# A change to a kernel

A Trainium2 kernel in raw Bass. Each change is traced through the code before it is run; then its result is given, and at the end why.

## The inputs

From the reference program:

~~~python
kernel_name = 'mk_pixart_resid_d1_seqx_r4_c5c29e'
~~~

The reference program's inputs, by name, type and shape:

~~~text
x: float32 [8, 256, 512]
ctx_2048: float32 [8, 256, 512]
itok_B_779_1933: int32 [8]
L0_ffn_gate_w: float32 [512, 8]
L0_ffn_w1: float32 [8, 512, 2048]
L0_ffn_b1: float32 [8, 2048]
L0_ffn_w2: float32 [8, 2048, 512]
L0_ffn_b2: float32 [8, 512]
L0_ffn_wd: float32 [8, 512, 32]
L0_ffn_wu: float32 [8, 32, 512]
L0_ffn_sw1: float32 [512, 2048]
L0_ffn_sb1: float32 [2048]
L0_ffn_sw2: float32 [2048, 512]
L0_ffn_sb2: float32 [512]
L0_ffn_swd: float32 [512, 32]
L0_ffn_swu: float32 [32, 512]
~~~

## The kernel

This version passes the check below. Parts that the changes do not touch are left out, as marked.

~~~python
from contextlib import ExitStack
import concourse.bass as bass
from concourse import mybir
import itertools
import numpy as np
F32 = mybir.dt.float32
BF16 = mybir.dt.bfloat16
I32 = mybir.dt.int32
ALU = mybir.AluOpType
ACT = mybir.ActivationFunctionType
X_AXIS = mybir.AxisListType.X
P = 128
B, C, L = 8, 256, 512
T, D = B * C, L
HEADS, HD = 8, 32
GROUPS = T // P
GH = P // HD
QT = L // P
UNITS = GH * QT
SCALE = 1.0 / (64 ** 0.5 * float(np.log(20)))
EPS = 1e-5
E, TOPK, RANK = 8, 2, 32
F = 4 * D
CAP = int(T * 1.25 / E)
SLOTS = TOPK * CAP
CH = SLOTS // P
KB, FB = D // P, F // P
PASS = 256
FIRST = [0, *range(1, GROUPS, PASS // P), GROUPS]
PASSES = len(FIRST) - 1
DROPPED = 1 << 14
STACK = 6
WIDE = RANK * 3
RANK_TILES = P // RANK
RANK_COLS = SLOTS // RANK_TILES
NX, NS = 4, 4
NPH = 8
NST = 3
WINDOWS = GROUPS // 2
SUMMED = [2, *range(4, GROUPS)]
EARLY = 8
LATE = 8
PREP = 3
ONES = 3
PARTS = [0, 10, 14, GROUPS]
MOST = max(b - a for a, b in zip(PARTS, PARTS[1:]))
ROWS = T + SLOTS
HP = P // TOPK
def over(stream):
    return next(stream, "over") == "over"
def groups_of(p):
    return range(FIRST[p], FIRST[p + 1])
def pass_of(g):
    p = (g + 1) // 2
    return p, (g - FIRST[p]) * P
def work_order():
    plan = []
    def add(*unit):
        plan.append(unit)
    def prepare(g):
        for name, gaps in (("stats", 1), ("aggr", 1), ("rstd", 4), ("norm", 1), ("x_hi", 2), ("x_lo", 1), ("c_lo", 1), ("bounce", 1)):
            add(name, g)
            for _ in range(gaps):
                yield
    def value_step(g, t):
        for k in (1,) if g in SUMMED else range(2):
            add("values", g, t, k)
    def average(g):
        for k in range(3):
            add("den", g, k)
            yield
        add("attn", g)
        yield
        add("resid", g)
        yield
    def norm2(g):
        for name, gaps in (("stats2", 1), ("aggr2", 1), ("rstd2", 4), ("norm2", 1)):
            add(name, g)
            for _ in range(gaps):
                yield
    def rows2(g):
        for name in ("x2_hi", "x2_lo"):
            add(name, g)
            yield
# ... lines 85 to 101 left out
    def max_rows(g):
        add("rows", g)
        for h in range(GH):
            yield
            add("row", g, h)
    def scores(first, last):
        for n in range(first, last):
            g, i = divmod(n, UNITS)
            add("score", g, i % GH * QT + i // GH if g == 0 else i)
            yield
    def shared_up(p):
        add("rank", p)
        yield
        for fb in range(FB):
            add("up", p, fb)
            yield
    def shared_down(p, c):
        for fb in range(FB):
            add("down", p, c, fb)
            if fb == FB - 1:
                add("y", p, c)
            yield
    def route(part):
        for k in range(19 + PARTS[part + 1] - PARTS[part]):
            add("route", part, k)
            yield
        for _ in range((4, 12, 24)[part]):
            yield
        add("place", part)
        for k in range(10):
            add("slot", part, k)
            yield
    def scatter(part):
        for g in range(PARTS[part], PARTS[part + 1]):
            for k in range(TOPK):
                add("scatter", g, k)
                for _ in range(1 if part == len(PARTS) - 2 else 2):
                    yield
    def one_of(streams, n=1):
        for _ in range(n):
            while streams and over(streams[0]):
                streams.pop(0)
    sums = []
    def ready_sums(done):
        while sums and sums[0][0] <= done:
            add("sum", *sums.pop(0)[1])
# ... lines 148 to 213 left out
        def next_scores():
            for _ in scores((a + 2) * UNITS + EARLY, (a + 3) * UNITS):
                yield
            add("parts", a + 2)
            for _ in scores((a + 3) * UNITS, (a + 4) * UNITS - LATE):
                yield
        score, rows = (next_scores(), max_rows(a + 2)) if more else (iter(()), iter(()))
# ... lines 221 to 266 left out
    def beside(*streams):
        streams = list(streams)
        while streams:
            streams = [s for s in streams if not over(s)]
            yield
    pieces, left_over, fourth = [], [], [prepare(3)]
    QUARTERS = (4, 8, 13, 18, 23, 28)
    def split_quarter(n):
        add("w_split", n)
        pieces.extend((n, a) for a in range(4))
    def low_piece():
        if pieces:
            add("w_lo", *pieces.pop(0))
# ... lines 280 to 335 left out
    def turn_slots(e):
        for c in range(CH):
            add("turn_x", e, c)
            for _ in range(6):
                yield
    def first_weights():
        add("wd", 0)
        for q in range(4):
            for _ in range(2 if q < 3 else 14):
                yield
            add("e_split", q)
            if q == 0:
                for c in range(CH):
                    add("turn_x", 0, c)
    def last_downs():
        for p in range(PASSES - 2, PASSES):
            for c in range(len(groups_of(p))):
                yield from shared_down(p, c)
# ... lines 354 to 360 left out
        for fb in range(FB):
# ... lines 362 to 380 left out
    for fb in range(FB):
        add("e_last", fb)
        if fb % 2 and fb // 2 < CH - 1:
            add("e_y", E - 1, fb // 2)
    add("e_y", E - 1, CH - 1)
    return plan
def blocks(e):
    return CH - 1 if e == E - 1 else CH
def build(nc, x, ctx_in, itok, gate_w, w1, b1, w2, b2, wd, wu, sw1, sb1, sw2, sb2, swd, swu, out):
    stack = ExitStack()
    with stack:
        def sb(name, shape, dt):
            return stack.enter_context(nc.sbuf_tensor(name, shape, dt))
        def sem(name):
            return stack.enter_context(nc.semaphore(name))
        mm, tr = nc.tensor.matmul, nc.tensor.transpose
        dv, ac, gp = nc.vector, nc.scalar, nc.gpsimd
        x_rows = x.rearrange("b c l -> (b c) l")
        ctx_rows = ctx_in.rearrange("b c l -> (b c) l")
        parts_dram = nc.dram_tensor("split_parts", [2, 4, P, L], BF16, kind="Internal").ap()
        xn_rows = nc.dram_tensor("normed_rows", [ROWS, 2 * D], BF16, kind="Internal").ap()
        table = nc.dram_tensor("slot_table", [E * SLOTS, 2], I32, kind="Internal").ap()
# ... lines 403 to 406 left out
        wuf, wus = sb("wuf", [WIDE, D], F32), sb("wus", [P, D], BF16)
        hidden = sb("hidden", [P, 2 * FB * SLOTS], BF16)
        hh, hl = (hidden[:, k * FB * SLOTS:(k + 1) * FB * SLOTS].rearrange("p (f n) -> p f n", n=SLOTS) for k in range(2))
        hf = [sb(f"hf{i}", [P, SLOTS], F32) for i in range(2)]
        low = [sb(f"low{i}", [P, SLOTS], BF16) for i in range(2)]
# ... lines 412 to 415 left out
        before = sb("before", [P, P], BF16)
# ... lines 417 to 423 left out
        gate = sb("gate", [P, KB, E], F32)
        logits = sb("logits", [P, GROUPS, E], F32)
        slots = sb("slots", [P, E, CH, 2], I32)
        counts = sb("counts", [1, TOPK * E], I32)
        base = nc.sbuf_base
        offset = [base + (-base) % 64]
        limit = nc.sbuf_usable_end
        def at(name, shape, dt, size):
            n = size
            for s in shape[1:]:
                n *= s
            t = nc.alloc_sbuf_tensor_at(name, shape, dt, offset=offset[0])
            offset[0] += n + (-n) % 64
            if offset[0] > limit:
                raise ValueError(f"{name} ends at {offset[0]}, {limit} is the limit")
            return t
# ... lines 440 to 447 left out
        QS, KS = zip(*[[at(f"{n}{i}", [P, GH, L], BF16, 2) for n in ("QS", "KS")] for i in range(NS)])
        VT = [at(f"VT{i}", [P, L], F32, 4) for i in range(2)]
# ... lines 450 to 459 left out
        MS = at("MS", [P, UNITS, HD], BF16, 2)
# ... lines 461 to 485 left out
        empty = slots[:, :, :, :].rearrange("p e c two -> p (e c) two")
# ... lines 487 to 491 left out
        yT = at("yT", [P, KB, SLOTS], F32, 4)
# ... lines 493 to 495 left out
        PB = stack.enter_context(nc.psum_tensor("banks", [P, 8, 512], F32))
        def bank(i):
            return PB[:, i, :]
# ... lines 499 to 524 left out
        s_down, s_y = sem("s_down"), sem("s_y")
        s_yst = [sem(f"s_yst{i}") for i in range(3)]
# ... lines 527 to 531 left out
        s_iota, s_fill, s_zero, s_spare = sem("s_iota"), sem("s_fill"), sem("s_zero"), sem("s_spare")
        s_rsub, s_rexp, s_counted, s_place, s_chosen, s_entry = (
            sem(n) for n in ("s_rsub", "s_rexp", "s_counted", "s_place", "s_chosen", "s_entry"))
        s_counts = sem("s_counts")
        s_scatter, s_table, s_others = sem("s_scatter"), sem("s_table"), sem("s_others")
        s_gather = [sem(f"s_gather{c}") for c in range(CH)]
        s_turned = sem("s_turned")
        s_ytc, s_yt = sem("s_ytc"), sem("s_yt")
        CONSTANTS, FILLS = 9, NS + 3
        plan = work_order()
        nth, kinds = {}, {}
        for unit in plan:
# ... lines 544 to 546 left out
        for unit in plan:
# ... lines 548 to 567 left out
        for unit in plan:
# ... lines 569 to 583 left out
        def place_bank(part):
            return (shared_bank_of[shared_unit[first_place]], 2, 5)[part]
        def sum_no(g, t, j):
            return 6 * SUMMED.index(g) + 2 * max(t - 1, 0) + j + 1
        def up_no(p, fb):
            return p * FB + fb + 1
        def e_up_no(e, fb):
            return PASSES * FB + e * FB + fb + 1
        def down_no(p):
            return FIRST[p + 1]
        def e_down_no(e, d):
            return GROUPS + e * KB + d + 1
        def e_y_no(e, c):
            return GROUPS + e * CH + c + 1
        def yst_before(n, r):
            return 16 * ((n - r + 2) // 3)
        def low_no(e):
            return PASSES + e + 1
        def split_no(j):
            return 8 + j + 1
        def sync_program(sp):
            dma = nc.sync.dma_start
            def load_quarter(n):
                e, q = divmod(n, 8)
                src = (w1[e].rearrange("(k p) f -> p k f", p=P)[:, :, q * 512:q * 512 + 512] if q < 4
                       else w2[e].rearrange("(k p) d -> p k d", p=P)[:, (q - 4) * 4:(q - 4) * 4 + 4, :])
                dma(stage[n % NST][:, :].rearrange("p (a w) -> p a w", w=512), src).then_inc(s_stage[n % NST], 16)
            for unit in plan:
# ... lines 612 to 663 left out
                elif kind == "w_load":
                    n = unit[1]
                    w, q = (sw1, n) if n < 4 else (sw2, n - 4)
                    src = (w.rearrange("(k p) f -> p k f", p=P)[:, :, q * 512:q * 512 + 512] if n < 4
                           else w.rearrange("(k p) d -> p k d", p=P)[:, q * 4:q * 4 + 4, :])
                    dma(hstage[n].rearrange("p (a w) -> p a w", w=512), src).then_inc(s_hstage[n], 16)
                elif kind == "rank_load":
                    dma(wdf[:, :, :], swd.rearrange("(k p) r -> p k r", p=P)).then_inc(s_wd, 16)
                    for j in range(3):
                        dma(wuf[j * RANK:(j + 1) * RANK, :], swu).then_inc(s_wu, 16)
                elif kind == "wd" and unit[1] < E:
                    e = unit[1]
                    sp.wait_ge(s_wdc, nth[unit] - 1)
                    dma(wdf[:, :, :], wd[e].rearrange("(k p) r -> p k r", p=P)).then_inc(s_wd, 16)
                elif kind == "wu":
                    e = unit[1]
# ... lines 680 to 682 left out
                    else:
                        sp.wait_ge(s_wuc, nth[unit] - 1)
                        sp.wait_ge(s_down, down_no(PASSES - 1) if e == 0 else e_down_no(e - 1, KB - 1))
                        for j in range(3):
                            dma(wuf[j * RANK:(j + 1) * RANK, :], wu[e]).then_inc(s_wu, 16)
                    for j in range(3):
                        dma(wus[96 + j:97 + j, :], b2parts[e:e + 1, j, :]).then_inc(s_rankb, 16)
                elif kind == "resid":
                    g = unit[1]
                    sp.wait_ge(s_out, g + 1)
                    dma(out[P * g:P * g + P, :], xin[g % NX][:, :]).then_inc(s_x1st[g % NX], 16)
                elif kind == "x2_lo":
                    g = unit[1]
                    sp.wait_ge(s_x2r, g + 1)
                    dma(xn_rows[P * g:P * g + P, :], x2r[g % 2][:, :, :].rearrange("p a d -> p (a d)")).then_inc(s_x2st[g % 2], 16)
                elif kind == "start_routing":
                    sp.wait_ge(s_iota, 6)
                    dma(table.rearrange("(e p c) two -> p e (c two)", p=P, c=CH),
                        empty[:, :, :].rearrange("p (e c) two -> p e (c two)", e=E)).then_inc(s_fill, 16)
                elif kind == "spare_rows":
                    sp.wait_ge(s_zero, 1)
                    for c in range(CH):
                        rows = slice(T + c * P, T + c * P + P)
                        dma(xn_rows[rows, :], zrows).then_inc(s_spare, 16)
                        dma(out[rows, :], zrows.bitcast(F32)).then_inc(s_spare, 16)
                elif kind == "first_stages":
                    sp.wait_ge(s_exp, UNITS * (GROUPS - 1))
                    for n in range(NST):
                        load_quarter(n)
                elif kind == "experts":
                    sp.wait_ge(s_pv, GROUPS * QT)
                    sp.wait_ge(s_exp, GROUPS * UNITS)
                    sp.wait_ge(s_logit, GROUPS)
                    sp.wait_ge(s_xt, GROUPS)
                    sp.wait_ge(s_scatter, 16 * GROUPS * TOPK)
                    of_all = table.rearrange("(e p c) two -> p e (c two)", p=P, c=CH)
                    into = slots[:, :, :, :].rearrange("p e c two -> p e (c two)")
                    dma(into[:, 0:1, :], of_all[:, 0:1, :]).then_inc(s_table, 16)
                    dma(into[:, 1:E, :], of_all[:, 1:E, :]).then_inc(s_others, 16)
                elif kind == "turn_x":
                    _, e, c = unit
                    sp.wait_ge(s_gather[c], 16 * (e + 1))
                    if e >= 2 and c == 0:
                        sp.wait_ge(s_up, e_up_no(e - 2, FB - 1))
                    for a, turned in enumerate((eth[e % 2], etl[e % 2])):
                        dma(turned[:, :, c * P:c * P + P], xg[:, c, a * D:a * D + D], transpose=True).then_inc(s_turned, 16)
                elif kind == "e_split":
                    j = unit[1]
# ... lines 731 to 736 left out
            for r in range(3):
                sp.wait_ge(s_yst[r], yst_before(n, r))
            for r in range(NX):
                sp.wait_ge(s_x1st[r], 16 * (GROUPS // NX))
            for r in range(2):
                sp.wait_ge(s_x2st[r], 16 * (GROUPS // 2))
            sp.wait_ge(s_fill, 16)
            sp.wait_ge(s_spare, 16 * 2 * CH)
            sp.wait_ge(s_last, 16 * CH)
            sp.wait_ge(s_scatter, 16 * GROUPS * TOPK)
        def pool_program(pool):
            gp.memset(ident[:, :], 0.0).then_inc(s_pool, 1)
# ... lines 749 to 763 left out
            for unit in plan:
# ... lines 765 to 821 left out
                elif kind == "scatter":
# ... lines 823 to 825 left out
                    if k == 0 and g in PARTS:
                        pool.wait_ge(s_iota, 6)
                        pool.wait_ge(s_fill, 16)
                        pool.wait_ge(s_entry, PARTS.index(g) + 1)
                    gp.indirect_dma_start(out=table, out_offset=bass.IndirectOffsetOnAxis(ap=slot_of[:, g, k:k + 1], axis=0),
                                          in_=entry[:, g, k, :], in_offset=None, bounds_check=E * SLOTS - 1,
                                          oob_is_err=False).then_inc(s_scatter, 16)
                elif kind == "gather":
                    e = unit[1]
                    if e == 0:
                        pool.wait_ge(s_table, 16)
                        pool.wait_ge(s_spare, 16 * 2 * CH)
                        for r in range(2):
                            pool.wait_ge(s_x2st[r], 16 * (GROUPS // 2))
# ... lines 840 to 843 left out
                    else:
                        pool.wait_ge(s_others, 16)
                        pool.wait_ge(s_turned, 16 * 2 * CH * e)
                        pool.wait_ge(s_up, e_up_no(e - 1, 1))
                    for c in range(CH):
                        gp.indirect_dma_start(out=xg[:, c, :], out_offset=None, in_=xn_rows,
                                              in_offset=bass.IndirectOffsetOnAxis(ap=slots[:, e, c, 0:1], axis=0),
                                              bounds_check=ROWS - 1, oob_is_err=True).then_inc(s_gather[c], 16)
                elif kind == "e_y":
                    _, e, c = unit
                    n = e_y_no(e, c) - 1
                    if c == 0:
                        for r in range(3):
                            pool.wait_ge(s_yst[r], yst_before(n, r))
                    pool.wait_ge(s_y, n + 1)
                    rows, landed = (yout[n % 3], s_yst[n % 3]) if e < E - 1 else (last_rows[c], s_last)
                    gp.indirect_dma_start(out=out, out_offset=bass.IndirectOffsetOnAxis(ap=slots[:, e, c, 0:1], axis=0),
                                          in_=rows[:, :], in_offset=None, bounds_check=ROWS - 1, oob_is_err=True,
                                          compute_op=ALU.add).then_inc(landed, 16)
        def act_program(act):
            act.wait_ge(s_pool, CONSTANTS)
            for unit in plan:
                kind = unit[0]
                if kind == "x_hi" and unit[1] != 1 or kind == "k_hi":
# ... lines 868 to 872 left out
                    act.wait_ge(s_c[g % 2], 16 * (g // 2 + 1))
                    ac.activation(split[g % 2][:, 2, :], cin[g % 2][:, :], ACT.Copy).then_inc(s_khi, 1)
                    if g >= 2:
                        act.wait_ge(s_norm, g - 1)
                        ac.activation(split[g % 2][:, 0, :], xn[:, :], ACT.Copy).then_inc(s_xhi, 1)
                elif kind == "fills" and unit[1] == 0:
                    act.wait_ge(s_scale, 1)
                    ac.activation(scales[:, :], scale_f[:, :], ACT.Ln).then_inc(s_act, 1)
                elif kind == "scales":
                    ac.activation(zero[:, :], half[:, :], ACT.Exp, scale=0.0)
                elif kind == "turn_v":
                    g = unit[1]
                    act.wait_ge(s_vt, g + 1)
                    if g >= 2:
                        act.wait_ge(s_pv, QT * (g - 1))
                    ac.activation(VT[g % 2][:, :], bank(4), ACT.Copy).then_inc(s_vtc, 1)
                elif kind == "row":
                    _, g, h = unit
# ... lines 891 to 956 left out
                elif kind == "y":
# ... lines 958 to 962 left out
                    b = shared_bank_of["down", p, c]
                    ac.activation(yout[n % 3][:, :], bank(b), ACT.Copy, scale=0.2).then_inc(s_y, 1)
                elif kind == "route" and unit[2] == 2:
                    part = unit[1]
                    gs = slice(PARTS[part], PARTS[part + 1])
                    act.wait_ge(s_rsub, part + 1)
                    ac.activation(probs[:, gs, :], probs[:, gs, :], ACT.Exp).then_inc(s_rexp, 1)
                elif kind == "e_split":
                    j = unit[1]
                    e, q = divmod(j, 8)
                    act.wait_ge(s_stage[j % NST], 16 * (j // NST + 1))
                    if q < 4:
                        if q == 0:
                            act.wait_ge(s_up, up_no(PASSES - 1, FB - 1) if e == 0 else e_up_no(e - 1, FB - 1))
                        dst = w1h[:, :, q * 512:q * 512 + 512]
                    else:
                        if q == 4:
                            act.wait_ge(s_down, down_no(PASSES - 1) if e == 0 else e_down_no(e - 1, KB - 1))
                        dst = w2h[:, (q - 4) * 4:(q - 4) * 4 + 4, :]
                    ac.activation(dst, stage[j % NST][:, :].rearrange("p (a w) -> p a w", w=512), ACT.Copy).then_inc(s_whi, 1)
                elif kind == "e_rank":
                    e = unit[1]
                    act.wait_ge(s_rank, PASSES + e + 1)
                    act.wait_ge(s_low, low_no(e) - 1)
                    b0 = pair("e_rank", e, 0)
# ... lines 988 to 991 left out
                elif kind == "e_up":
                    _, e, fb = unit
                    n = e * FB + fb
                    act.wait_ge(s_up, e_up_no(e, fb))
                    act.wait_ge(s_hl, PASSES * FB + max(n - 1, 0))
                    b0 = pair("e_up", e, fb)
                    ac.activation(by_half(hf[n % 2][:, :]), PB[:, b0:b0 + 2, 0:CAP].rearrange("p j (c r) -> p j c r", r=HP), ACT.Gelu,
                                  bias=b1cols[:, e * FB + fb:e * FB + fb + 1]).then_inc(s_gelu, 1)
                elif kind == "e_down" and unit[3] == FB - 1:
                    _, e, d, _ = unit
                    act.wait_ge(s_down, e_down_no(e, d))
                    b0 = pair(kind, e, d)
                    n = blocks(e)
                    ac.activation(by_half(yT[:, d, 0:n * P]), PB[:, b0:b0 + 2, 0:n * HP].rearrange("p j (c r) -> p j c r", r=HP),
                                  ACT.Copy).then_inc(s_ytc, 1)
                elif kind == "e_y":
                    _, e, c = unit
                    n = e_y_no(e, c) - 1
                    act.wait_ge(s_yt, e * CH + c + 1)
                    if e < E - 1:
                        act.wait_ge(s_yst[n % 3], 16 * (n // 3))
                    elif c == 0:
                        act.wait_ge(s_wlo, 8 * E)
                    if e == 0 and c == 0:
                        act.wait_ge(s_table, 16)
                    ac.activation(yout[n % 3][:, :] if e < E - 1 else last_rows[c][:, :],
                                  bank(4 + (e * CH + c) % 2 if c < blocks(e) else 6), ACT.Copy,
                                  scale=slots[:, e, c, 1:2].bitcast(F32)).then_inc(s_y, 1)
        def half_of(ap, j=None):
            if j is None:
                return ap[:, 0:CAP].rearrange("p (c r) -> p c r", r=HP)
            return ap.rearrange("p (c r) -> p c r", r=P)[:, :, j * HP:j * HP + HP]
        def by_half(ap):
            return ap.rearrange("p (c j r) -> p j c r", j=TOPK, r=HP)
        def pair_no(kind, e, k):
            return e * (1 + FB + KB) + {"e_rank": 0, "e_up": 1, "e_down": 1 + FB}[kind] + k
        def pair(kind, e, k):
            return pair_no(kind, e, k) % 2 * 2
        def dve_program(dve):
            dve.wait_ge(s_pool, CONSTANTS)
            chain = 0
            def link(issued):
                nonlocal chain
                issued.then_inc(s_dve, 1)
                chain += 1
            for unit in plan:
# ... lines 1038 to 1051 left out
                elif kind in ("rstd", "rstd2"):
                    k = int(kind == "rstd2")
                    dve.wait_ge(s_dve, mark_stat)
                    dv.tensor_scalar(mv[:, k, 2:3], mv[:, k, 1:2], EPS, None, ALU.add).then_inc(s_eps2 if k else s_eps, 1)
                elif kind == "norm":
                    g = unit[1]
# ... lines 1058 to 1252 left out
                elif kind in ("route", "slot"):
# ... lines 1254 to 1257 left out
                    def wide(ap):
                        return ap[:, gs].unsqueeze(2).to_broadcast([P, n, E])
                    def over_groups(ap):
                        return ap.unsqueeze(1).to_broadcast([P, n, E])
# ... lines 1262 to 1313 left out
                    if k == 0:
                        dve.wait_ge(s_place, part + 1)
                        dv.tensor_tensor(ch, bank(place_bank(part))[:, 0:n_all], oh, ALU.mult).then_inc(s_chosen, 1)
                        if part == 2:
                            dv.tensor_scalar(counts[:, :], bank(5)[0:1, P:P + TOPK * E], float(CAP), 1.0,
                                             ALU.min, ALU.max).then_inc(s_counts, 1)
                        dve.wait_ge(s_chosen, part + 1)
                        continue
                    if k > 1:
                        dve.wait_ge(s_dve, chain)
# ... lines 1324 to 1342 left out
        def pe_program(pe):
            pe.wait_ge(s_pool, CONSTANTS)
            count_regs = [nc.tensor.alloc_register(f"count{k}") for k in range(TOPK * E)]
            rows_of = {}
            def slot_cols(e, j):
                return nc.tensor.shape_register(4 * (e % 2) + j)
            def bank_cols(e, j):
                return nc.tensor.shape_register(4 * (e % 2) + 2 + j)
            def shared_bank(unit):
                turn = shared_unit[first_place] if unit[0] == "place" else unit
                if turn == shared_unit[first_place] and turn == unit:
                    pe.wait_ge(s_chosen, 1)
                b, was = shared_bank_of[turn], shared_before[turn]
                if was is None:
                    pe.wait_ge(s_exp, UNITS * (2 if b > 5 else GROUPS))
                    if b > 5:
                        pe.wait_ge(s_max, 2 * UNITS + EARLY)
                elif was[0] == "rank":
                    pe.wait_ge(s_rgelu, was[1] + 1)
                elif was[0] == "up":
                    pe.wait_ge(s_gelu, up_no(was[1], was[2]))
                elif was[0] == "turn":
                    pe.wait_ge(s_logit, was[1] + 1)
                else:
                    pe.wait_ge(s_y, FIRST[was[1]] + was[2] + 1)
                return b
            def wait_for_pair(kind, e, k):
                n = pair_no(kind, e, k) - 2
                if n < 0:
                    return
                e, k = divmod(n, 1 + FB + KB)
                if k == 0:
                    pe.wait_ge(s_rgelu, PASSES + e + 1)
                elif k <= FB:
                    pe.wait_ge(s_gelu, e_up_no(e, k - 1))
                else:
                    pe.wait_ge(s_ytc, e * KB + k - FB)
            for unit in plan:
                kind = unit[0]
# ... lines 1382 to 1550 left out
                elif kind == "place":
# ... lines 1552 to 1566 left out
                    mm(bank(b)[:, 0:n_all], ones[:, :], earlier[:, first:last, :].rearrange("p g k -> p (g k)"),
                       start=False, stop=True).then_inc(s_place, 1)
                elif kind == "experts":
                    pe.wait_ge(s_pv, GROUPS * QT)
                    pe.wait_ge(s_exp, GROUPS * UNITS)
                    pe.wait_ge(s_logit, GROUPS)
                    pe.wait_ge(s_chosen, 3)
                    pe.wait_ge(s_counts, 1)
                    pe.wait_ge(s_den, GROUPS)
                    pe.wait_ge(s_attn, GROUPS)
                elif kind in ("e_rank", "e_up"):
# ... lines 1578 to 1581 left out
                    hi, lo = eth[e % 2], etl[e % 2]
                    k = 0
                    if kind == "e_rank" and e == 0:
                        pe.wait_ge(s_counts, 1)
                        nc.tensor.reg_load(count_regs, counts[0:1, :])
                    if kind == "e_rank":
                        for j in range(TOPK):
                            used = nc.tensor.snap(count_regs[j * E + e], min_val=1, max_val=CAP)
                            rows_of[j] = (used + (CH - 1)) * 205 >> 10
                            nc.tensor.move_shape([slot_cols(e, j), bank_cols(e, j)], [[(1, rows_of[j]), (P, CH)], [(1, rows_of[j]), (HP, CH)]])
                        pe.wait_ge(s_turned, 16 * 2 * CH * (e + 1))
                        pe.wait_ge(s_wdc, e + 2)
                        for weights, data in ((wdh, hi), (wdh, lo), (wdl, hi)):
# ... lines 1595 to 1600 left out
                    else:
# ... lines 1602 to 1605 left out
                        for weights, data in ((w1h, hi), (w1h, lo), (w1l, hi)):
                            for kb in range(KB):
                                k += 1
                                for j in range(TOPK):
                                    issued = mm(half_of(bank(b0 + j)).shape_from_register(bank_cols(e, j)),
                                                weights[:, kb, f0:f0 + P],
                                                half_of(data[:, kb, :], j).shape_from_register(slot_cols(e, j)),
                                                start=k == 1, stop=k == 3 * KB)
                        issued.then_inc(s_up, 1)
                elif kind == "e_down":
                    _, e, d, fb = unit
                    b0 = pair(kind, e, d)
                    rows = slice(d * P, d * P + P)
                    if fb == 0:
                        wait_for_pair(kind, e, d)
                        pe.wait_ge(s_low, low_no(e))
                        if d == 0 and blocks(e) < CH:
                            for j in range(TOPK):
                                nc.tensor.move_shape([slot_cols(e, j), bank_cols(e, j)],
                                                     [[(1, rows_of[j]), (P, blocks(e))], [(1, rows_of[j]), (HP, blocks(e))]])
                        if d == 0:
                            pe.wait_ge(s_wuc, e + 2)
                            pe.wait_ge(s_rankb, 48 * (e + 2))
                        for j in range(TOPK):
                            mm(half_of(bank(b0 + j)).shape_from_register(bank_cols(e, j)), wus[:, rows],
                               half_of(low[(PASSES + e) % 2][:, :], j).shape_from_register(slot_cols(e, j)), start=True, stop=False)
                    if d == 0:
                        pe.wait_ge(s_hl, e_up_no(e, fb))
                        if fb % 4 == 0:
                            pe.wait_ge(s_whi, split_no(8 * e + 4 + fb // 4))
                            pe.wait_ge(s_wlo, 8 * e + 4 + fb // 4 + 1)
                    for k, (w, a) in enumerate(((w2h, hh), (w2l, hh), (w2h, hl))):
                        for j in range(TOPK):
                            issued = mm(half_of(bank(b0 + j)).shape_from_register(bank_cols(e, j)), w[:, fb, rows],
                                        half_of(a[:, fb, :], j).shape_from_register(slot_cols(e, j)),
                                        start=False, stop=(fb, k) == (FB - 1, 2))
                    if fb == FB - 1:
                        issued.then_inc(s_down, 1)
                elif kind == "e_last":
                    fb = unit[1]
                    cols = slice((CH - 1) * P, CH * P)
                    if fb == 0:
                        mm(bank(6), low[(PASSES + E - 1) % 2][:, cols], wus[:, :], start=True, stop=False)
                    for k, (a, w) in enumerate(((hh, w2h), (hh, w2l), (hl, w2h))):
                        issued = mm(bank(6), a[:, fb, cols], w[:, fb, :], start=False, stop=(fb, k) == (FB - 1, 2))
                    if fb == FB - 1:
                        issued.then_inc(s_yt, 1)
                elif kind == "e_y" and unit[2] < blocks(unit[1]):
                    _, e, c = unit
                    m = e * CH + c
                    b = 4 + m % 2
                    pe.wait_ge(s_ytc, KB * (e + 1))
                    if m >= 2:
                        pe.wait_ge(s_y, GROUPS + m - 1)
                    for d in range(KB):
                        issued = tr(bank(b)[:, d * P:d * P + P], yT[:, d, c * P:c * P + P], ident[:, :])
                    issued.then_inc(s_yt, 1)
        block = stack.enter_context(nc.Block())
        @block.sync
        def _(engine):
            sync_program(engine)
        @block.gpsimd
        def _(engine):
            pool_program(engine)
        @block.scalar
        def _(engine):
            act_program(engine)
        @block.vector
        def _(engine):
            dve_program(engine)
        @block.tensor
        def _(engine):
            pe_program(engine)
_INPUTS = ["x", "ctx_2048", "itok_B_779_1933", "L0_ffn_gate_w", "L0_ffn_w1", "L0_ffn_b1", "L0_ffn_w2", "L0_ffn_b2",
           "L0_ffn_wd", "L0_ffn_wu", "L0_ffn_sw1", "L0_ffn_sb1", "L0_ffn_sw2", "L0_ffn_sb2", "L0_ffn_swd", "L0_ffn_swu"]
def kernel(**inputs):
# ... lines 1682 to 1685 left out
    for name in _INPUTS:
        a = np.ascontiguousarray(inputs[name])
        arrays[f"in_{name}"] = a
        args.append(nc.dram_tensor(f"in_{name}", a.shape, mybir.dt.from_np(a.dtype), kind="ExternalInput").ap())
    out = nc.dram_tensor("out_rows", (ROWS, D), F32, kind="ExternalOutput").ap()
# ... lines 1691 to 1694 left out
~~~

## The check

Each version is built for the chip and then run in the instruction-level simulator with its race detector on. The run must end, and the outputs must be finite and agree with the reference within bounds. A version can fail by a data race, a semaphore race, a deadlock, NaN or inf, wrong values, a read of memory that it has not written, or a refusal by the build. The simulator fills memory that was never written with NaN and refuses most reads of bytes that still belong to an earlier tile.

## Change 1, to the kernel above

~~~diff
--- before.py
+++ after.py
@@ -45,7 +45,6 @@
 PARTS = [0, 10, 14, GROUPS]
 MOST = max(b - a for a, b in zip(PARTS, PARTS[1:]))
 ROWS = T + SLOTS
-HP = P // TOPK
 def over(stream):
     return next(stream, "over") == "over"
 def groups_of(p):
@@ -381,11 +380,11 @@
     for fb in range(FB):
         add("e_last", fb)
         if fb % 2 and fb // 2 < CH - 1:
-            add("e_y", E - 1, fb // 2)
-    add("e_y", E - 1, CH - 1)
+            add("e_y", E - 1, fb // 2 + 1)
+    add("e_y", E - 1, 0)
     return plan
-def blocks(e):
-    return CH - 1 if e == E - 1 else CH
+def first_block(e):
+    return 1 if e == E - 1 else 0
 def build(nc, x, ctx_in, itok, gate_w, w1, b1, w2, b2, wd, wu, sw1, sb1, sw2, sb2, swd, swu, out):
     stack = ExitStack()
     with stack:
@@ -424,7 +423,7 @@
         gate = sb("gate", [P, KB, E], F32)
         logits = sb("logits", [P, GROUPS, E], F32)
         slots = sb("slots", [P, E, CH, 2], I32)
-        counts = sb("counts", [1, TOPK * E], I32)
+        counts, late_count = sb("counts", [1, TOPK * E], I32), sb("late_count", [1, 1], I32)
         base = nc.sbuf_base
         offset = [base + (-base) % 64]
         limit = nc.sbuf_usable_end
@@ -697,8 +696,8 @@
                     dma(xn_rows[P * g:P * g + P, :], x2r[g % 2][:, :, :].rearrange("p a d -> p (a d)")).then_inc(s_x2st[g % 2], 16)
                 elif kind == "start_routing":
                     sp.wait_ge(s_iota, 6)
-                    dma(table.rearrange("(e p c) two -> p e (c two)", p=P, c=CH),
-                        empty[:, :, :].rearrange("p (e c) two -> p e (c two)", e=E)).then_inc(s_fill, 16)
+                    dma(table.rearrange("(e c p) two -> p e c two", p=P, c=CH),
+                        empty[:, :, :].rearrange("p (e c) two -> p e c two", e=E)).then_inc(s_fill, 16)
                 elif kind == "spare_rows":
                     sp.wait_ge(s_zero, 1)
                     for c in range(CH):
@@ -715,10 +714,9 @@
                     sp.wait_ge(s_logit, GROUPS)
                     sp.wait_ge(s_xt, GROUPS)
                     sp.wait_ge(s_scatter, 16 * GROUPS * TOPK)
-                    of_all = table.rearrange("(e p c) two -> p e (c two)", p=P, c=CH)
-                    into = slots[:, :, :, :].rearrange("p e c two -> p e (c two)")
-                    dma(into[:, 0:1, :], of_all[:, 0:1, :]).then_inc(s_table, 16)
-                    dma(into[:, 1:E, :], of_all[:, 1:E, :]).then_inc(s_others, 16)
+                    of_all = table.rearrange("(e c p) two -> p e c two", p=P, c=CH)
+                    dma(slots[:, 0, :, :], of_all[:, 0, :, :]).then_inc(s_table, 16)
+                    dma(slots[:, 1:E, :, :], of_all[:, 1:E, :, :]).then_inc(s_others, 16)
                 elif kind == "turn_x":
                     _, e, c = unit
                     sp.wait_ge(s_gather[c], 16 * (e + 1))
@@ -852,10 +850,10 @@
                 elif kind == "e_y":
                     _, e, c = unit
                     n = e_y_no(e, c) - 1
-                    if c == 0:
+                    if c == first_block(e):
                         for r in range(3):
-                            pool.wait_ge(s_yst[r], yst_before(n, r))
-                    pool.wait_ge(s_y, n + 1)
+                            pool.wait_ge(s_yst[r], yst_before(e_y_no(e, 0) - 1, r))
+                    pool.wait_ge(s_y, e_y_no(e, 0) + (c - first_block(e)) % CH)
                     rows, landed = (yout[n % 3], s_yst[n % 3]) if e < E - 1 else (last_rows[c], s_last)
                     gp.indirect_dma_start(out=out, out_offset=bass.IndirectOffsetOnAxis(ap=slots[:, e, c, 0:1], axis=0),
                                           in_=rows[:, :], in_offset=None, bounds_check=ROWS - 1, oob_is_err=True,
@@ -995,34 +993,35 @@
                     act.wait_ge(s_up, e_up_no(e, fb))
                     act.wait_ge(s_hl, PASSES * FB + max(n - 1, 0))
                     b0 = pair("e_up", e, fb)
-                    ac.activation(by_half(hf[n % 2][:, :]), PB[:, b0:b0 + 2, 0:CAP].rearrange("p j (c r) -> p j c r", r=HP), ACT.Gelu,
+                    ac.activation(by_choice(hf[n % 2][:, :]), PB[:, b0:b0 + 2, 0:CAP], ACT.Gelu,
                                   bias=b1cols[:, e * FB + fb:e * FB + fb + 1]).then_inc(s_gelu, 1)
                 elif kind == "e_down" and unit[3] == FB - 1:
                     _, e, d, _ = unit
                     act.wait_ge(s_down, e_down_no(e, d))
                     b0 = pair(kind, e, d)
-                    n = blocks(e)
-                    ac.activation(by_half(yT[:, d, 0:n * P]), PB[:, b0:b0 + 2, 0:n * HP].rearrange("p j (c r) -> p j c r", r=HP),
-                                  ACT.Copy).then_inc(s_ytc, 1)
+                    skip = first_block(e) * P
+                    if skip:
+                        ac.activation(yT[:, d, skip:CAP], bank(b0)[:, skip:CAP], ACT.Copy)
+                        ac.activation(yT[:, d, CAP:SLOTS], bank(b0 + 1)[:, 0:CAP], ACT.Copy).then_inc(s_ytc, 1)
+                    else:
+                        ac.activation(by_choice(yT[:, d, :]), PB[:, b0:b0 + 2, 0:CAP], ACT.Copy).then_inc(s_ytc, 1)
                 elif kind == "e_y":
                     _, e, c = unit
                     n = e_y_no(e, c) - 1
-                    act.wait_ge(s_yt, e * CH + c + 1)
+                    act.wait_ge(s_yt, e * CH + (c - first_block(e)) % CH + 1)
                     if e < E - 1:
                         act.wait_ge(s_yst[n % 3], 16 * (n // 3))
-                    elif c == 0:
+                    elif c == first_block(e):
                         act.wait_ge(s_wlo, 8 * E)
                     if e == 0 and c == 0:
                         act.wait_ge(s_table, 16)
                     ac.activation(yout[n % 3][:, :] if e < E - 1 else last_rows[c][:, :],
-                                  bank(4 + (e * CH + c) % 2 if c < blocks(e) else 6), ACT.Copy,
+                                  bank(4 + (e * CH + c) % 2 if c >= first_block(e) else 6), ACT.Copy,
                                   scale=slots[:, e, c, 1:2].bitcast(F32)).then_inc(s_y, 1)
-        def half_of(ap, j=None):
-            if j is None:
-                return ap[:, 0:CAP].rearrange("p (c r) -> p c r", r=HP)
-            return ap.rearrange("p (c r) -> p c r", r=P)[:, :, j * HP:j * HP + HP]
-        def by_half(ap):
-            return ap.rearrange("p (c j r) -> p j c r", j=TOPK, r=HP)
+        def of_choice(ap, j, skip=0):
+            return ap[:, j * CAP + skip:j * CAP + CAP]
+        def by_choice(ap):
+            return ap.rearrange("p (j r) -> p j r", j=TOPK)
         def pair_no(kind, e, k):
             return e * (1 + FB + KB) + {"e_rank": 0, "e_up": 1, "e_down": 1 + FB}[kind] + k
         def pair(kind, e, k):
@@ -1317,6 +1316,9 @@
                         if part == 2:
                             dv.tensor_scalar(counts[:, :], bank(5)[0:1, P:P + TOPK * E], float(CAP), 1.0,
                                              ALU.min, ALU.max).then_inc(s_counts, 1)
+                            dve.wait_ge(s_counts, 1)
+                            dv.tensor_scalar(late_count[:, :], counts[0:1, E - 1:E], float(P), 1.0,
+                                             ALU.subtract, ALU.max).then_inc(s_counts, 1)
                         dve.wait_ge(s_chosen, part + 1)
                         continue
                     if k > 1:
@@ -1343,11 +1345,9 @@
         def pe_program(pe):
             pe.wait_ge(s_pool, CONSTANTS)
             count_regs = [nc.tensor.alloc_register(f"count{k}") for k in range(TOPK * E)]
-            rows_of = {}
-            def slot_cols(e, j):
-                return nc.tensor.shape_register(4 * (e % 2) + j)
-            def bank_cols(e, j):
-                return nc.tensor.shape_register(4 * (e % 2) + 2 + j)
+            late_reg = nc.tensor.alloc_register("late_count")
+            def used_cols(e, j):
+                return nc.tensor.shape_register(TOPK * (e % 2) + j)
             def shared_bank(unit):
                 turn = shared_unit[first_place] if unit[0] == "place" else unit
                 if turn == shared_unit[first_place] and turn == unit:
@@ -1571,7 +1571,7 @@
                     pe.wait_ge(s_exp, GROUPS * UNITS)
                     pe.wait_ge(s_logit, GROUPS)
                     pe.wait_ge(s_chosen, 3)
-                    pe.wait_ge(s_counts, 1)
+                    pe.wait_ge(s_counts, 2)
                     pe.wait_ge(s_den, GROUPS)
                     pe.wait_ge(s_attn, GROUPS)
                 elif kind in ("e_rank", "e_up"):
@@ -1582,13 +1582,13 @@
                     hi, lo = eth[e % 2], etl[e % 2]
                     k = 0
                     if kind == "e_rank" and e == 0:
-                        pe.wait_ge(s_counts, 1)
+                        pe.wait_ge(s_counts, 2)
                         nc.tensor.reg_load(count_regs, counts[0:1, :])
+                        nc.tensor.reg_load([late_reg], late_count[0:1, :])
                     if kind == "e_rank":
                         for j in range(TOPK):
                             used = nc.tensor.snap(count_regs[j * E + e], min_val=1, max_val=CAP)
-                            rows_of[j] = (used + (CH - 1)) * 205 >> 10
-                            nc.tensor.move_shape([slot_cols(e, j), bank_cols(e, j)], [[(1, rows_of[j]), (P, CH)], [(1, rows_of[j]), (HP, CH)]])
+                            nc.tensor.move_shape([used_cols(e, j)], [[(1, used)]])
                         pe.wait_ge(s_turned, 16 * 2 * CH * (e + 1))
                         pe.wait_ge(s_wdc, e + 2)
                         for weights, data in ((wdh, hi), (wdh, lo), (wdl, hi)):
@@ -1607,28 +1607,28 @@
                             for kb in range(KB):
                                 k += 1
                                 for j in range(TOPK):
-                                    issued = mm(half_of(bank(b0 + j)).shape_from_register(bank_cols(e, j)),
+                                    issued = mm(bank(b0 + j)[:, 0:CAP].shape_from_register(used_cols(e, j)),
                                                 weights[:, kb, f0:f0 + P],
-                                                half_of(data[:, kb, :], j).shape_from_register(slot_cols(e, j)),
+                                                of_choice(data[:, kb, :], j).shape_from_register(used_cols(e, j)),
                                                 start=k == 1, stop=k == 3 * KB)
                         issued.then_inc(s_up, 1)
                 elif kind == "e_down":
                     _, e, d, fb = unit
                     b0 = pair(kind, e, d)
                     rows = slice(d * P, d * P + P)
+                    skips = (first_block(e) * P, 0)
                     if fb == 0:
                         wait_for_pair(kind, e, d)
                         pe.wait_ge(s_low, low_no(e))
-                        if d == 0 and blocks(e) < CH:
-                            for j in range(TOPK):
-                                nc.tensor.move_shape([slot_cols(e, j), bank_cols(e, j)],
-                                                     [[(1, rows_of[j]), (P, blocks(e))], [(1, rows_of[j]), (HP, blocks(e))]])
+                        if d == 0 and first_block(e):
+                            used = nc.tensor.snap(late_reg, min_val=1, max_val=CAP - P)
+                            nc.tensor.move_shape([used_cols(e, 0)], [[(1, used)]])
                         if d == 0:
                             pe.wait_ge(s_wuc, e + 2)
                             pe.wait_ge(s_rankb, 48 * (e + 2))
                         for j in range(TOPK):
-                            mm(half_of(bank(b0 + j)).shape_from_register(bank_cols(e, j)), wus[:, rows],
-                               half_of(low[(PASSES + e) % 2][:, :], j).shape_from_register(slot_cols(e, j)), start=True, stop=False)
+                            mm(bank(b0 + j)[:, skips[j]:CAP].shape_from_register(used_cols(e, j)), wus[:, rows],
+                               of_choice(low[(PASSES + e) % 2][:, :], j, skips[j]).shape_from_register(used_cols(e, j)), start=True, stop=False)
                     if d == 0:
                         pe.wait_ge(s_hl, e_up_no(e, fb))
                         if fb % 4 == 0:
@@ -1636,27 +1636,27 @@
                             pe.wait_ge(s_wlo, 8 * e + 4 + fb // 4 + 1)
                     for k, (w, a) in enumerate(((w2h, hh), (w2l, hh), (w2h, hl))):
                         for j in range(TOPK):
-                            issued = mm(half_of(bank(b0 + j)).shape_from_register(bank_cols(e, j)), w[:, fb, rows],
-                                        half_of(a[:, fb, :], j).shape_from_register(slot_cols(e, j)),
+                            issued = mm(bank(b0 + j)[:, skips[j]:CAP].shape_from_register(used_cols(e, j)), w[:, fb, rows],
+                                        of_choice(a[:, fb, :], j, skips[j]).shape_from_register(used_cols(e, j)),
                                         start=False, stop=(fb, k) == (FB - 1, 2))
                     if fb == FB - 1:
                         issued.then_inc(s_down, 1)
                 elif kind == "e_last":
                     fb = unit[1]
-                    cols = slice((CH - 1) * P, CH * P)
+                    cols = slice(0, P)
                     if fb == 0:
                         mm(bank(6), low[(PASSES + E - 1) % 2][:, cols], wus[:, :], start=True, stop=False)
                     for k, (a, w) in enumerate(((hh, w2h), (hh, w2l), (hl, w2h))):
                         issued = mm(bank(6), a[:, fb, cols], w[:, fb, :], start=False, stop=(fb, k) == (FB - 1, 2))
                     if fb == FB - 1:
                         issued.then_inc(s_yt, 1)
-                elif kind == "e_y" and unit[2] < blocks(unit[1]):
+                elif kind == "e_y" and unit[2] >= first_block(unit[1]):
                     _, e, c = unit
                     m = e * CH + c
                     b = 4 + m % 2
                     pe.wait_ge(s_ytc, KB * (e + 1))
                     if m >= 2:
-                        pe.wait_ge(s_y, GROUPS + m - 1)
+                        pe.wait_ge(s_y, GROUPS + max(e * CH, m - 1 - first_block(e)))
                     for d in range(KB):
                         issued = tr(bank(b)[:, d * P:d * P + P], yT[:, d, c * P:c * P + P], ident[:, :])
                     issued.then_inc(s_yt, 1)
~~~

### Trace

1. Diff in order.
 - `HP` goes. The tail plan now emits `e_y` 7 with c = 1..4, then 0. `blocks` becomes `first_block`.
 - `late_count` [1,1] I32 is new.
 - The `table` fill and read-back go from (e p c) to (e c p).
 - Pool `e_y` waits change on `s_yst` and `s_y`.
 - ACT: `e_up`, `e_down` (two activations for expert 7) and `e_y` waits and banks.
 - Helpers `of_choice` and `by_choice` replace `half_of` and `by_half`.
 - DVE: a second `s_counts` op.
 - PE: `late_reg`, `used_cols`, `s_counts` 2, new column slices in `e_up`, `e_down`, `e_last`, and a new `s_y` wait in `e_y`.

2. Layout. CAP = 2048·1.25/8 = 320, SLOTS = 640, CH = 5. Before, slot s sat at p = s//5, c = s%5, so choice 0 (s < 320) held p < 64, the first 64 columns of each block. Now s = c·128 + p, and the `eth`/`etl` column c·128 + p equals s. Choice j then owns columns 320j to 320j+319, which is `ap[:, j * CAP + skip:j * CAP + CAP]`. The first `used` columns are the filled ones. The old grouping implies slot numbers ordered by choice then rank; the lines forming `slot_of` are left out and unchanged. Fill and read-back share one map, so an unfilled `slots[p,e,c]` gets back the same spare-row value as before.

3. DMA legality. The table side is p step 2, e step 1280, c step 256, two step 1, with partitions in dim 0 of the SBUF side. Runs are 8 bytes: 128·40 = 5120 in all, 320 per engine over 16 engines, far below the 65,535 limit the Trainium skill gives in its DMA page. Each DMA still adds 16, so `s_fill`, `s_table` and `s_others` keep their totals.

4. Does an old helper name survive in hidden lines? The `e_rank` matmul and its ACT reader are partly left out, outside every hunk. A plain contiguous 320-column split would be right in both layouts. Nothing printed contradicts it; no finding is drawn from unseen lines.

5. Counts. DVE writes `counts` (`s_counts` 1), waits for 1, then reads `counts[0:1, E-1:E]`, choice 0 of expert 7 under index j·E+e = 7. The result is max(count−128, 1), between 1 and 192. Its increment makes 2. PE waits for 2 before both `reg_load`s. Same-engine read-after-write is closed by that wait. Values are small integers, exact in fp32. Snap bounds 1..192 match CAP−P.

6. Shape registers. Indices 2(e%2)+j use 0..3, with no clash between adjacent experts. For expert 7, `used_cols(7,0)` is rewritten at d = 0, fb = 0, when the printed pair order puts all `e_up` of 7 earlier. Are any later users of register 0 wrong? The remaining users are `e_down` j = 0, all with skip 128; `e_last` uses static shapes. Choice 1 keeps its full count with skip 0. Matching source and output both start at 128 and end at 320.

7. ACT shapes. `by_choice(hf)` is [128,2,320], equal to `PB[:, b0:b0+2, 0:CAP]`. For expert 7, yT 128:320 takes 192 columns and yT 320:640 takes 320. Blocks 1..4 are covered exactly; block 0 is computed by `e_last` on columns 0:128.

8. Unused columns. With used = 250, bank columns 250..319 are stale. Are they ever unwritten? The earlier kernel also read all of 0:320 while writing only part. The earlier attention writes to these banks are in hidden lines, but the tail 306..319 was stale then too, and banks are 512-wide outputs of score work. `hf` copies finite leftovers, and their table entries send them to spare rows. If choice 0 of expert 7 has fewer than 128 tokens, `e_last` works on the same kind of columns. Late count 0 becomes 1, so the matmul computes one harmless extra column.

9. ACT pair without an increment. The first expert-7 activation carries no `then_inc`; the second raises `s_ytc`. Could PE read yT 128:320 too soon? The Trainium skill calls the ScalarE queue strict FIFO and says engine-attached updates fire on completion. It does not expressly say an earlier ACT write has landed once a later one completes, though the second reads 320 columns against 192 on the same pipeline. There is no read-after-write within ACT here, only PE waiting for the later of two. This remains the residual doubt, and covers release of `bank(b0)` likewise.

10. Tail transposes. m = 36,37,38,39 use banks 4,5,4,5. m = 34 (expert 6, c 4) used bank 4; m = 33 used bank 5.
 - m = 36 waits GROUPS + max(35, 34) = 51, meaning all 35 earlier expert evacuations: covers 34.
 - m = 37 waits 51: covers 33.
 - m = 38 waits 16+36 = 52, the evacuation of 36.
 - m = 39 waits 53, the evacuation of 37.
 For e = 1, c = 0, m = 5 the wait is 16+max(5,4) = 21, one stricter. Its producer `e_y` 0,4 precedes it in plan order and needs transposes already issued and earlier accumulates on `s_yst`, which also come before it in the plan, so no cycle forms.

11. `s_yt` for expert 7: c = 1 waits 36, c = 4 waits 39, c = 0 waits 35+4+1 = 40. PE raises it four times for c = 1..4 (after fb = 1,3,5,7) and once at `e_last` fb 15: 40. ACT reads bank 6 for c = 0, where `e_last` wrote.

12. Pool. Expert 7, c = 1: waits `yst_before(51, r)`, every earlier accumulate, then `s_y` 52+0. c = 4 waits 55, c = 0 waits 52+4 = 56. Total `s_y` is 16+40 = 56. Since a token takes two different experts, blocks of one expert hit distinct tokens, and experts stay separated by the `s_yst` waits. `last_rows` is guarded by `s_wlo` 8E at c = 1, the first ACT use. `s_last` ends at 80.

13. Space grows by one 4-byte-per-partition tensor before `sbuf_base`; the total cannot be formed from printed lines.

14. Weighing. Every renumbered semaphore meets its producer and the layout is consistent at both ends. No certain fault appears. The riskiest access is the PE read of yT 128:320 for expert 7, closed by `pe.wait_ge(s_ytc, KB * (e + 1))` given in-order ScalarE completion. Next comes reuse of bank 4 at m = 36, closed by the `max(e * CH, ...)` wait. The forecast is a pass.

Verdict before the run: it passes the check (chance of passing: 83 in 100).

### Result

The version passed the check. It also gave the right result on a Trainium2 chip.

## Why change 1 passed

A near version deadlocked:

~~~text
DeadlockException: Deadlock detected!
simulate(): machine quiescent with 5 timeline(s) still parked — deadlock:
  Core 0: PL is stuck at I-1608 (EventSemaphore, just before kernel.py:858): s_yst0 (Sem169) is 272 and must be >= 288. Everything found on this core that adds to it has run; PL I-1597 (DMACopy, kernel.py:858) is the last in program order.
  Core 0: SP is stuck at I-923 (EventSemaphore): s_last (Sem172) is 0 and must be >= 80. PL I-1612 (DMACopy, kernel.py:858) would add 16, but comes 3 instructions after I-1608, where PL is stuck; 4 more instructions would add to it.
[cut]
~~~

From that version to this one:

~~~diff
--- before.py
+++ after.py
@@ -853,5 +853,5 @@
                     if c == first_block(e):
                         for r in range(3):
-                            pool.wait_ge(s_yst[r], yst_before(n, r))
+                            pool.wait_ge(s_yst[r], yst_before(e_y_no(e, 0) - 1, r))
                     pool.wait_ge(s_y, e_y_no(e, 0) + (c - first_block(e)) % CH)
                     rows, landed = (yout[n % 3], s_yst[n % 3]) if e < E - 1 else (last_rows[c], s_last)
@@ -1657,5 +1657,5 @@
                     pe.wait_ge(s_ytc, KB * (e + 1))
                     if m >= 2:
-                        pe.wait_ge(s_y, GROUPS + m - 1 - first_block(e))
+                        pe.wait_ge(s_y, GROUPS + max(e * CH, m - 1 - first_block(e)))
                     for d in range(KB):
                         issued = tr(bank(b)[:, d * P:d * P + P], yT[:, d, c * P:c * P + P], ident[:, :])
~~~

The easiest place to break is the Pool gate before expert 7's accumulates. Its first block is now c = 1, so `n` there is 16+35+1 = 52. Expert 7's own blocks add to `s_last`, not to `s_yst`, so only 51 adds ever reach the three `s_yst` semaphores: 17 each, or 272.

The near version waited for `yst_before(n, r)`. With n = 52 and r = 0 that is 16·(54//3) = 288, which counts block (7,0) as if it had already gone out through `yout`. The message matches: `s_yst0` "is 272 and must be >= 288", and everything that adds to it has run. SP then waits for `s_last` at 80, whose adds come after the Pool wait.

The passing line uses `yst_before(e_y_no(e, 0) - 1, r)`. With 51 it gives 272 for r = 0, 1 and 2: exactly the adds that exist, and all earlier accumulates.

The rule comes from the code's arithmetic and the message: a wait may not ask for more than its producers add. The companion wait fits the new order as well: `s_y` at 52 + (c−1)%5 gives 52 for c = 1 and 56 for c = 0.

The trace in hindsight. The forecast was right. Step 12 decided it, in "waits `yst_before(51, r)`, every earlier accumulate"; recounted, that is 272 per semaphore, although the step did not work out the value or the 288 that index 52 would demand. Step 11's total of 40 on `s_yt` also holds: 35, four transposed blocks and `e_last`. Step 6 has one slip: its "register 0" should be shape register 2, since by its own formula `used_cols(7, 0)` is 2·(7%2)+0 = 2; its conclusion stands, because the remaining users of that register are the `e_down` matmuls with j = 0. 

Steps 2, 4 and 8 leaned on left-out lines for slot numbering, the `e_rank` operands and earlier bank contents. The result settles these for the tested inputs. Step 9's doubt about the ScalarE activation without an increment did not show as a fault in the simulator run, and the chip run gave the right result; neither proves a general ordering rule.

To carry over. When a change reorders blocks so that the first one handled no longer has index 0, recompute each wait derived from the block's index and compare it with the increments that really exist, especially where the last group signals a different semaphore.
